# A change to a kernel

A Trainium2 kernel in raw Bass. Each change is traced through the code before it is run; then its result is given, and at the end why.

## The inputs

The reference program's inputs, by name, type and shape:

~~~text
L0_attn_x: float32 [4, 1024, 128]
L0_attn_Wq: float32 [128, 128]
L0_attn_bq: float32 [128]
L0_attn_Wk: float32 [128, 128]
L0_attn_bk: float32 [128]
L0_attn_Wv: float32 [128, 128]
L0_attn_bv: float32 [128]
L0_attn_Wo: float32 [128, 128]
L0_attn_bo: float32 [128]
L0_attn_rel_emb: float32 [32, 16]
L0_ffn_q_node_w: float32 [15, 128]
L0_ffn_q_node_b: float32 [15]
L0_ffn_q_w1: float32 [16, 128, 64]
L0_ffn_q_b1: float32 [16, 64]
L0_ffn_q_w2: float32 [16, 64, 128]
L0_ffn_q_b2: float32 [16, 128]
L0_ffn_k_node_w: float32 [15, 128]
L0_ffn_k_node_b: float32 [15]
L0_ffn_k_w1: float32 [16, 128, 64]
L0_ffn_k_b1: float32 [16, 64]
L0_ffn_k_w2: float32 [16, 64, 128]
L0_ffn_k_b2: float32 [16, 128]
L0_ffn_v_node_w: float32 [15, 128]
L0_ffn_v_node_b: float32 [15]
L0_ffn_v_w1: float32 [16, 128, 64]
L0_ffn_v_b1: float32 [16, 64]
L0_ffn_v_w2: float32 [16, 64, 128]
L0_ffn_v_b2: float32 [16, 128]
L1_attn_Wq: float32 [128, 128]
L1_attn_Wk: float32 [128, 128]
L1_attn_Wv: float32 [128, 128]
L1_ffn_W_r: float32 [128, 128]
L1_ffn_W_k: float32 [128, 128]
L1_ffn_W_v: float32 [128, 128]
L1_ffn_mu_r: float32 [128]
L1_ffn_mu_k: float32 [128]
~~~

## The kernel

This version passes the check below. Parts that the changes do not touch are left out, as marked.

~~~python
from contextlib import ExitStack
import concourse.bass as bass
from concourse import mybir
ALU = mybir.AluOpType
ACT = mybir.ActivationFunctionType
AXX = mybir.AxisListType.X
F32, F32R = mybir.dt.float32, mybir.dt.float32r
BF16 = mybir.dt.bfloat16
P = 128
B = 4
T = 1024
D = 128
HEADS = 16
HD = D // HEADS
NT = B * T // P
TPB = T // P
CH = 512
TPC = CH // P
CPB = T // CH
NCH = B * T // CH
EPS = 1e-5
# ... lines 22 to 40 left out
PAIRS = 6
# ... lines 42 to 48 left out
class Mem:
    def __init__(self, nc, ctx, tag):
        self.nc, self.ctx, self.tag = nc, ctx, tag
    def sb(self, name, shape, dt=F32):
        return self.ctx.enter_context(self.nc.sbuf_tensor(f"{self.tag}_{name}", shape, dt))
    def ps(self, name, shape, dt=F32):
        return self.ctx.enter_context(self.nc.psum_tensor(f"{self.tag}_{name}", shape, dt))
# ... lines 56 to 107 stand in the diff
        for t in range(TPC):
            last = pe.transpose(out[:, t * P:(t + 1) * P], self.xn[:, c % 2, t, :], identf[:, :])
        last.then_inc(self.xn_turned, 1)
def project_heads(nc, m, g, w, ins=None):
    first = ins is not None
    norm = Norm(m, g["x"])
# ... lines 114 to 117 left out
    psT = [m.ps(f"psT{u}", [P, CH]) for u in range(2)]
    psQK = [m.ps(f"psQK{u}", [P, 2, CH]) for u in range(2)]
    psV = [m.ps(f"psV{u}", [P, CH]) for u in range(2)]
# ... lines 121 to 124 left out
    if first:
        squares = ["L0_attn_Wq", "L0_attn_Wk", "L0_attn_Wv", "L0_attn_Wo", "L1_ffn_W_r", "L1_ffn_W_k", "L1_ffn_W_v"]
        wnat = m.sb("wnat", [P, 7, D])
        nodes_nat = m.sb("nodes_nat", [FF * NODES, D])
# ... lines 129 to 144 left out
    with nc.Block() as block:
        @block.sync
        def _(sp):
            def load_x(c):
                src = bass.AP(ins["L0_attn_x"].tensor, c * CH * D, [[D, P], [P * D, TPC], [1, D]])
                sp.dma_start(g["x"][:, c * TPC:(c + 1) * TPC, :], src).then_inc(x_loaded[c], 16)
            def opening():
# ... lines 152 to 154 left out
                for i in range(4):
                    sp.dma_start(wnat[:, i, :], ins[squares[i]]).then_inc(heads_loaded, 16)
                load_x(1)
                for i in range(4, 7):
                    sp.dma_start(wnat[:, i, :], ins[squares[i]]).then_inc(rest_loaded, 16)
# ... lines 160 to 167 left out
                for half in (0, HALF):
                    sp.dma_start(g["masks"][HALF - half:P - half, 1, :, :], g["masks"][half:half + HALF, 0, :, :]).then_inc(masks_swapped, 16)
# ... lines 170 to 175 left out
            def store(c, part, ready):
                sp.wait_ge(ready, 2 * c + 2)
                u = c % BUFS
                at = c // CPB * (PAIRS * P * T) + c % CPB * CH
# ... lines 180 to 199 left out
        def _(dve):
# ... lines 201 to 216 left out
            def values(c):
# ... lines 218 to 220 left out
                if first:
                    bv = g["bv"][:, :]
                    bv = bass.AP(bv.tensor, bv.offset, [list(bv.ap[0]), [0, TPC], [HD, HEADS], [1, HD]])
                    dve.tensor_tensor(v_all, vin, bv, ALU.add).then_inc(v_taken, 1)
# ... lines 225 to 233 left out
            for k in range(NCH + 2):
                if k < NCH:
                    norm.refine(dve, k)
                if k == 0 and first:
                    dve.wait_ge(heads_turned, 1)
                    dve.tensor_copy(g["w_a"][:, :, :], psQK[1][:, 0, :].rearrange("p (i d) -> p i d", d=D)).then_inc(heads_copied, 1)
# ... lines 240 to 245 left out
        def _(pool):
            if first:
                pool.memset(g["identf"][:, :], 0.0).then_inc(made, 1)
# ... lines 249 to 260 left out
            def bias(c):
                if c == 0:
                    pool.wait_ge(bo_loaded, 16)
                pool.wait_ge(norm.xn_ready, c + 1)
                xs = g["x"][:, c * TPC:(c + 1) * TPC, :]
                pool.tensor_tensor(xs, xs, g["bo"][:, :].unsqueeze(1).to_broadcast([P, TPC, D]), ALU.add).then_inc(x_biased, 1)
# ... lines 267 to 274 left out
        def _(act):
            def turned(c):
                act.wait_ge(norm.xn_turned, c + 1)
                if c >= 2:
                    act.wait_ge(v_done, c - 1)
                act.activation(xnT[:, c % 2, :], psT[c % 2][:, :], ACT.Copy).then_inc(xnT_ready, 1)
            def high(c, i):
# ... lines 282 to 285 left out
                if first:
                    act.activation(out, src, ACT.Identity, bias=g["bias_qk"][:, i:i + 1]).then_inc(hi_ready, 1)
                else:
                    act.activation(out, src, ACT.Copy, scale=HEAD_SCALE if i == 0 else 1.0).then_inc(hi_ready, 1)
            def middle(c, i):
                act.wait_ge(rest_ready, 2 * c + i + 1)
                act.activation(parts[c % BUFS][:, i, 1, :], rest[:, c % 2, i, :], ACT.Copy).then_inc(mid_ready, 1)
            if first:
# ... lines 294 to 298 left out
                act.activation(erow[:, :], psV[1][0:HEADS, 0:ERW], ACT.Exp, scale=HEAD_SCALE).then_inc(erow_ready, 1)
            norm.take_root(act, 0)
            for k in range(NCH + 2):
# ... lines 302 to 309 left out
                if k == 0 and first:
                    act.wait_ge(rest_turned, 1)
                    act.activation(g["w_d"][:, :, :], psQK[1][:, 1, 0:3 * D].rearrange("p (i d) -> p i d", d=D), ACT.Copy).then_inc(rest_copied, 1)
                    act.activation(g["node_wT"][:, 0:FF * NODES], psQK[1][:, 1, 3 * D:3 * D + FF * NODES], ACT.Copy).then_inc(rest_copied, 1)
# ... lines 314 to 321 left out
        def _(pe):
            def turn(c):
                if c >= 2:
                    pe.wait_ge(xnT_ready, c - 1)
                norm.turn(pe, c, psT[c % 2], g["identf"])
            def project(c):
                pe.wait_ge(xnT_ready, c + 1)
                if c == 0 and first:
                    pe.wait_ge(heads_copied, 1)
                if c == 1 and first:
                    pe.wait_ge(rest_copied, 2)
                    pe.wait_ge(erow_ready, 1)
                for i in range(2):
                    if c >= 2:
                        pe.wait_ge(rest_ready, 2 * (c - 2) + i + 1)
                    pe.matmul(psQK[c % 2][:, i, :], w[:, i, :], xnT[:, c % 2, :], start=True, stop=True).then_inc(qk_done, 1)
                if c >= 2:
                    pe.wait_ge(v_taken, c - 1)
                for t in range(TPC):
                    last = pe.matmul(psV[c % 2][:, t * D:(t + 1) * D], xnT[:, c % 2, t * P:(t + 1) * P], w[:, 2, :], start=True, stop=True)
                last.then_inc(v_done, 1)
# ... lines 343 to 351 left out
            if first:
# ... lines 353 to 355 left out
                pe.transpose(psQK[1][:, 1, 3 * D:3 * D + FF * NODES], nodes_nat[:, :], g["identf"][0:FF * NODES, 0:FF * NODES]).then_inc(rest_turned, 1)
# ... lines 357 to 360 left out
class Ring:
    def __init__(self, order, heads, banks):
        self.order, self.heads, self.banks = order, heads, banks
# ... lines 364 to 373 left out
def load_parts(sp, tile, src, n, done):
    at = (n % B) * PAIRS * P * T + (n // B) * HD * T
    for r in (0, HALF):
        sp.dma_start(tile[r:r + PROWS, :], bass.AP(src.tensor, at, [[P * T, PAIRS], [T, HD], [1, T]])).then_inc(done, 16)
# ... lines 378 to 382 left out
def attend_causal(nc, m, g):
# ... lines 384 to 397 left out
    def place(kb, qb):
        for unit, pieces in enumerate(PIECES):
            at = unit * CH
# ... lines 401 to 428 left out
    with nc.Block() as block:
# ... lines 430 to 460 left out
        def _(dve):
            for u in range(BUFS):
                dve.memset(kS[u][:, :], 1.0).then_inc(cleared, 1)
            for n in range(NG):
                p = n % 2
                for i, blocks in enumerate(MAXIMA):
                    dve.wait_ge(maxima_done, n * NM + i + 1)
                    at = 0
# ... lines 469 to 481 left out
                dve.tensor_scalar(nm[:, p, 0, :], mx[:, p, :], -1.0, None, ALU.mult).then_inc(nm_hi, 1)
                dve.wait_ge(nm_hi, n + 1)
                dve.scalar_tensor_tensor(nm[:, p, 1, :], mx[:, p, :], -1.0, nm[:, p, 0, :], ALU.mult, ALU.subtract).then_inc(nm_ready, 1)
        @block.gpsimd
        def _(pool):
# ... lines 487 to 498 left out
            for n in range(NG):
                pr = probs[n % 2]
                for kb, unit in zip(NEAR_ORDER, NEAR_AFTER):
# ... lines 502 to 504 left out
                    pool.tensor_tensor(pr[:, a:a + w], pr[:, a:a + w], bass.AP(eb.tensor, eb.offset + NEAR - 1, [list(eb.ap[0]), [-1, w]]),
                                       ALU.mult).then_inc(near_done, 1)
# ... lines 507 to 509 left out
        def _(act):
            def take_rows(n):
# ... lines 512 to 514 left out
                act.activation(mrow[n % 2][:, :], ring.bank(ring.rows(n))[0:SHIFTS * TPB, 0:P], ACT.Copy).then_inc(slot_taken, 1)
            def take_o(n):
# ... lines 517 to 519 left out
                act.activation(oT[n % 2][:, :], psO[:, 0:2 * P], ACT.Copy).then_inc(o_taken, 1)
# ... lines 521 to 537 left out
        def _(pe):
# ... lines 539 to 542 left out
            def maxima(n, i):
# ... lines 544 to 550 left out
                ps = psM[k % 2]
                at = 0
# ... lines 553 to 573 left out
            def scores(n, unit):
# ... lines 575 to 579 left out
                ps, r = ring.bank(i), ring.row(i)
                at = 0
# ... lines 582 to 638 left out
def attend_full(nc, m, g):
# ... lines 640 to 666 left out
    with nc.Block() as block:
# ... lines 668 to 708 left out
        def _(pool):
# ... lines 710 to 732 left out
            for n in range(NG):
# ... lines 734 to 736 left out
                for kb in range(TPB):
                    pool.wait_ge(slot_taken, ring.index(n, (kb, kb * P // CH)) + 1)
                    pool.tensor_tensor(masked[n % 2][:, kb, :], probs[n % 2][:, kb, kb * P:(kb + 1) * P], g["tri"][:, 0:P],
                                       ALU.mult).then_inc(near_done, 1)
        @block.scalar
        def _(act):
            def take_rows(n):
# ... lines 744 to 746 left out
                act.activation(mrow[n % 2][:, :], ring.bank(ring.rows(n))[0:SHIFTS * TPB, 0:P], ACT.Copy).then_inc(slot_taken, 1)
            def take_o(n):
# ... lines 749 to 751 left out
                act.activation(oT[n % 2][:, :], psO[:, 0:2 * P], ACT.Copy).then_inc(o_taken, 1)
# ... lines 753 to 770 left out
        def _(pe):
# ... lines 772 to 802 left out
            def values(n, kb):
# ... lines 804 to 825 left out
                if kb in (3, 7):
                    half = kb // 4
# ... lines 828 to 876 left out
class Gather:
    def __init__(self, nc, m, g):
        self.g = g
        self.den, self.rden = m.sb("den", [P, B, P]), m.sb("rden", [P, B, P])
        self.num = [m.sb(f"num{i}", [P, T]) for i in range(2)]
        self.inv = [m.sb(f"inv{i}", [P, T]) for i in range(2)]
        self.den_loaded = [m.sem(f"den_loaded{b}") for b in range(B)]
        self.rden_stored = [m.sem(f"rden_stored{b}") for b in range(B)]
        self.loaded = [m.sem(f"heads_loaded{b}") for b in range(B)]
        self.rden_ready, self.att_ready = m.sem("rden_ready"), m.sem("att_ready")
# ... lines 887 to 889 left out
    def divide(self, pool, c, att):
        b = c // CPB
        if c % CPB == 0:
            pool.wait_ge(self.loaded[b], 32)
        num, inv = (t[b % 2][:, :] for t in (self.num, self.inv))
        at, step = (0, 2 * P) if c % CPB == 0 else ((TPC - 1) * 2 * P + P, -2 * P)
        num, inv = (bass.AP(t.tensor, t.offset + at, [list(t.ap[0]), [step, TPC], [1, P]]) for t in (num, inv))
        pool.tensor_tensor(att.rearrange("p (t w) -> p t w", w=P), num, inv, ALU.mult).then_inc(self.att_ready, 1)
# ... lines 898 to 916 left out
    def load_num(self, sp, b):
        o = self.g["o_dram"].tensor
        sp.dma_start(self.num[b % 2][:, :], bass.AP(o, b * (VW * T), [[B * VW * T, HEADS], [T, HD], [1, T]])).then_inc(self.loaded[b], 16)
    def load_inv(self, sp, b):
        sp.wait_ge(self.rden_stored[b], 16)
# ... lines 922 to 929 stand in the diff
    limit = m.sb("limit", [P, NN])
    bits = m.sb("bits", [P, 2, TPC, NN, 2], BF16)
    way = [m.sb(f"way{d}", [P, TPC * TREES, 2 ** (d + 1)], BF16) for d in range(1, DEPTH - 1)]
    sel = m.sb("sel", [P, 2, TPC, SELROW], BF16)
    b2f, b2d = m.sb("b2f", [P, FF, D]), m.sb("b2d", [P, FF, D])
    b2s = m.sb("b2s", [P, PARTS, FF, D], BF16)
    psY = [m.ps(f"psY{u}", [P, TPC, D]) for u in range(2)]
    psT = [m.ps(f"psT{u}", [P, CH]) for u in range(2)]
    psN = [m.ps(f"psN{u}", [P, TPC, NN]) for u in range(2)]
    psL = [m.ps(f"psL{u}", [P, CH], BF16) for u in range(2)]
    projected, added, limit_ready = m.sem("projected"), m.sem("added"), m.sem("limit_ready")
# ... lines 941 to 949 left out
    with nc.Block() as block:
        @block.sync
        def _(sp):
# ... lines 953 to 959 left out
            gather.load(sp)
# ... lines 961 to 965 left out
            gather.load_rest(sp, 2)
            load_weights(1)
            gather.load_rest(sp, 3)
# ... lines 969 to 982 left out
        def _(pool):
            def divide(c):
                if c >= AHEAD:
                    pool.wait_ge(projected, c - AHEAD + 1)
                gather.divide(pool, c, att[:, c % AHEAD, :])
# ... lines 988 to 997 left out
            def split_second_bias():
# ... lines 999 to 1007 left out
                for i, (rows, at, part) in enumerate(((slice(0, SELROW), 0, 0), (slice(SELROW, P), 0, 1), (slice(SELROW, P), 1, 2))):
                    pool.wait_ge(b2p_done, i + 1)
                    pool.tensor_copy(g["b2p"][rows, at, :, :], b2s[rows, part, :, :]).then_inc(b2p_done, 1)
                pool.wait_ge(b2p_done, 4)
            pool.memset(b2f[:, :, :], 0.0).then_inc(b2_cleared, 1)
            for c in range(AHEAD):
                divide(c)
            for k in range(NCH):
                if k + AHEAD < NCH:
                    divide(k + AHEAD)
# ... lines 1018 to 1023 left out
        def _(dve):
            def add(c):
                xs = g["x"][:, c * TPC:(c + 1) * TPC, :]
                dve.wait_ge(projected, c + 1)
                dve.tensor_tensor(xs, psY[c % 2][:, :, :], xs, ALU.add).then_inc(added, 1)
                dve.wait_ge(added, c + 1)
                norm.statistics(dve, c)
            def route(c):
                u = c % 2
                dve.wait_ge(noded, c + 1)
                if c >= 2:
                    dve.wait_ge(sel_ready, c - 1)
                for side, op in ((1, ALU.is_ge), (0, ALU.is_lt)):
                    dve.tensor_tensor(bits[:, u, :, :, side], psN[u][:, :, :], limit[:, :].unsqueeze(1).to_broadcast([P, TPC, NN]), op).then_inc(bits_ready, 1)
                dve.wait_ge(bits_ready, 2 * c + 2)
                taken = bits[:, u, :, :, :]
                def turns(d):
                    return bass.AP(taken.tensor, taken.offset + 2 * (2 ** d - 1), [list(taken.ap[0]), [2 * NODES, TPC * TREES], [2, 2 ** d], [1, 2]])
                def reached(t, step, count):
                    return bass.AP(t.tensor, t.offset, [list(t.ap[0]), [step, TPC * TREES], [1, count], [0, 2]])
                def children(t):
                    return t.rearrange("p k (n s) -> p k n s", s=2)
                if c >= 1:
                    dve.wait_ge(way_ready[1], c)
                dve.tensor_tensor(children(way[0][:, :, :]), reached(taken, 2 * NODES, 2), turns(1), ALU.mult).then_inc(way_ready[0], 1)
                dve.wait_ge(way_ready[0], c + 1)
                if c >= 1:
                    dve.wait_ge(sel_ready, c)
                dve.tensor_tensor(children(way[1][:, :, :]), reached(way[0][:, :, :], 4, 4), turns(2), ALU.mult).then_inc(way_ready[1], 1)
                dve.wait_ge(way_ready[1], c + 1)
                if c >= 2:
                    dve.wait_ge(sel_turned, c - 1)
                leaf = sel[:, u, :, :].rearrange("p t (f n s) -> p (t f) n s", f=TREES, s=2)
                dve.tensor_tensor(leaf, reached(way[1][:, :, :], 8, 8), turns(3), ALU.mult).then_inc(sel_ready, 1)
            for b in range(B):
# ... lines 1059 to 1071 stand in the diff
                act.wait_ge(norm.xn_turned, c + 1)
                if c >= 2:
                    act.wait_ge(noded, c - 1)
                    act.wait_ge(low_done, c - 1)
                act.activation(xnT[:, c % 2, :], psT[c % 2][:, :], ACT.Copy).then_inc(xnT_ready, 1)
                act.activation(g["x_hi"][:, c * CH:(c + 1) * CH], psT[c % 2][:, :], ACT.Copy).then_inc(high_ready, 1)
            def selected(c):
                act.wait_ge(sel_turned, c + 1)
# ... lines 1080 to 1094 stand in the diff
                pe.wait_ge(gather.att_ready, c + 1)
                if c >= 2:
                    pe.wait_ge(added, c - 1)
                for t in range(TPC):
                    last = pe.matmul(psY[c % 2][:, t, :], att[:, c % AHEAD, t * P:(t + 1) * P], g["w_a"][:, 3, :], start=True, stop=True)
                last.then_inc(projected, 1)
            def turn(c):
                if c >= 2:
                    pe.wait_ge(high_ready, c - 1)
                norm.turn(pe, c, psT[c % 2], g["identf"])
            def nodes(c):
                pe.wait_ge(xnT_ready, c + 1)
                if c >= 2:
                    pe.wait_ge(bits_ready, 2 * (c - 1))
                for t in range(TPC):
                    last = pe.matmul(psN[c % 2][:, t, :], xnT[:, c % 2, t * P:(t + 1) * P], g["node_wT"][:, :], start=True, stop=True)
                last.then_inc(noded, 1)
            def select(c):
                pe.wait_ge(sel_ready, c + 1)
                if c >= 2:
                    pe.wait_ge(sel_taken, c - 1)
                for t in range(TPC):
                    for r in (0, SELROW):
                        last = pe.transpose(psL[c % 2][r:r + SELROW, t * P:(t + 1) * P], sel[:, c % 2, t, :], g["identb"][:, :], tile_position=(0, r))
# ... lines 1119 to 1133 stand in the diff
    LAG = 3
    CHUNKS = FF * NCH
    TILES = CHUNKS * HID
    hid = [m.sb(f"hid{i}", [P, CH]) for i in range(NT_)]
    hid_hi = [m.sb(f"hid_hi{i}", [P, CH], F32R) for i in range(NH)]
# ... lines 1139 to 1143 left out
    psH = [m.ps(f"psH{i}", [P, CH]) for i in range(NP)]
    psO = [m.ps(f"psO{i}", [P, CH]) for i in range(2)]
    psV = m.ps("psV", [P, CH])
# ... lines 1147 to 1151 left out
    with nc.Block() as block:
# ... lines 1153 to 1173 left out
        def _(pe):
            def hidden(n):
# ... lines 1176 to 1183 left out
                ps = psH[n % NP]
                pe.matmul(ps[:, :], w1_hi[:, rows], g["x_hi"][:, toks], start=True, stop=False)
                pe.matmul(ps[:, :], w1_hi[:, rows], g["x_lo"][:, toks], start=False, stop=False)
                pe.matmul(ps[:, :], w1_lo[:, rows], g["x_hi"][:, toks], start=False, stop=True).then_inc(hidden_done, 1)
            def output(n):
# ... lines 1189 to 1192 left out
                ps = psO[c % 2]
# ... lines 1194 to 1196 left out
                pe.matmul(ps[:, :], w2_hi[:, rows], hid_hi[n % NH][:, :], start=i == 0, stop=False)
# ... lines 1198 to 1202 left out
                pe.matmul(ps[:, :], w2_hi[:, rows], hid_lo[n % NH][:, :], start=False, stop=i == HID - 1).then_inc(used, 1)
            def turn(k):
                pe.wait_ge(out_taken, (FF - 1) * NCH + k + 1)
                if k >= 1:
                    pe.wait_ge(v_taken, k)
                for t in range(TPC):
                    last = pe.transpose(psV[:, t * P:(t + 1) * P], vT[:, t * P:(t + 1) * P], g["identf"][:, :])
                last.then_inc(v_turned, 1)
# ... lines 1211 to 1220 left out
        def _(act):
            def take(c):
                f, k = c // NCH, c % NCH
                act.wait_ge(used, (c + 1) * HID)
                if f < FF - 1:
                    act.activation(g["qkT"][:, f, k * CH:(k + 1) * CH], psO[c % 2][:, :], ACT.Copy).then_inc(out_taken, 1)
                else:
                    if k >= 1:
                        act.wait_ge(v_turned, k)
                    act.activation(vT[:, :], psO[c % 2][:, :], ACT.Copy).then_inc(out_taken, 1)
            def keep(k):
                act.wait_ge(v_turned, k + 1)
                act.activation(g["v_tok"][:, k * TPC:(k + 1) * TPC, :], psV[:, :].rearrange("p (t d) -> p t d", t=TPC), ACT.Copy).then_inc(v_taken, 1)
            for n in range(TILES):
# ... lines 1235 to 1237 left out
                act.activation(hid_hi[n % NH][:, :], hid[n % NT_][:, :], ACT.Relu).then_inc(hi_ready, 1)
# ... lines 1239 to 1246 left out
        def _(dve):
            def choose(n):
# ... lines 1249 to 1256 left out
                dve.scalar_tensor_tensor(hid[n % NT_][:, :], psH[n % NP][:, :], g["b1"][:, f, i:i + 1], chosen[d % NM][:, e, :],
                                         ALU.add, ALU.mult).then_inc(hid_ready, 1)
# ... lines 1259 to 1269 left out
def attend_wide(nc, m, g):
# ... lines 1271 to 1273 left out
    turned = [m.sb(f"turned{i}", [P, T]) for i in range(2)]
    mx, nmx, den, rden = m.sb("mx", [P, 2]), m.sb("nmx", [P, 2]), m.sb("den", [P, 2]), m.sb("rden", [P, 2])
    psS = [m.ps(f"psS{i}", [P, T]) for i in range(2)]
    psT = m.ps("psT", [P, 2, CH])
    psY = m.ps("psY", [P, CH])
    q_staged, scored, max_taken, shift_ready = m.sem("q_staged"), m.sem("scored"), m.sem("max_taken"), m.sem("shift_ready")
    exp_done, flipped, valued, added, rden_ready = (m.sem(n) for n in ("exp_done", "flipped", "valued", "added", "rden_ready"))
# ... lines 1281 to 1285 left out
    with nc.Block() as block:
        @block.tensor
        def _(pe):
# ... lines 1289 to 1298 left out
            def turn(b, qb, first):
                n = b * TPB + qb
                pe.wait_ge(exp_done, n + 1)
                for h in range(2):
                    if not first or qb:
                        pe.wait_ge(flip_taken[h], n)
                    for k in range(4):
                        kb = 4 * h + k
                        last = pe.transpose(psT[:, h, k * P:(k + 1) * P], probs[qb % 2][:, kb * P:(kb + 1) * P], g["identf"][:, :])
                    last.then_inc(flipped, 1)
            def value(b, qb, first):
                n = b * TPB + qb
                if not first or qb:
                    pe.wait_ge(added, n)
# ... lines 1313 to 1336 left out
        def _(dve):
            def body(b, first):
                def shift(qb):
# ... lines 1340 to 1346 left out
                    dve.tensor_scalar(nmx[:, p:p + 1], mx[:, p:p + 1], -SC, None, ALU.mult).then_inc(shift_ready, 1)
                def flip(qb):
                    n = b * TPB + qb
                    dve.wait_ge(flipped, 2 * n + 2)
                    dve.tensor_copy(turned[qb % 2][:, CH:T], psT[:, 1, :]).then_inc(flip_taken[1], 1)
                def finish(qb):
                    n = b * TPB + qb
                    p = qb % 2
                    if not first or qb >= 1:
                        dve.wait_ge(added, n)
# ... lines 1357 to 1359 left out
                    dve.scalar_tensor_tensor(g["x"][:, b * TPB + qb, :], psY[:, 0:D], rden[:, p:p + 1], g["x"][:, b * TPB + qb, :],
                                             ALU.mult, ALU.add).then_inc(added, 1)
                shift(0)
                shift(1)
                for qb in range(TPB):
                    flip(qb)
                    if qb + 2 < TPB:
                        shift(qb + 2)
# ... lines 1368 to 1370 left out
        def _(act):
            def body(b, first):
                def exponentials(qb):
                    n = b * TPB + qb
                    p = qb % 2
                    act.wait_ge(shift_ready, n + 1)
# ... lines 1377 to 1379 left out
                    act.activation(probs[p][:, :], psS[p][:, :], ACT.Exp, bias=nmx[:, p:p + 1], scale=SC,
                                   accum_out=den[:, p:p + 1]).then_inc(exp_done, 1)
                exponentials(0)
                for qb in range(TPB):
                    n = b * TPB + qb
                    act.wait_ge(flipped, 2 * n + 1)
                    if not first or qb >= 2:
                        act.wait_ge(valued, n - 1)
                    act.activation(turned[qb % 2][:, 0:CH], psT[:, 0, :], ACT.Copy).then_inc(flip_taken[0], 1)
                    if qb + 1 < TPB:
# ... lines 1390 to 1397 stand in the diff
    prev = m.sb("prev", [P, 2, 2, CH])
    mix = m.sb("mix", [P, 2, 2, CH])
# ... lines 1400 to 1412 stand in the diff
        return c // CPB, c % CPB * CH
    with nc.Block() as block:
        @block.sync
        def _(sp):
            gather.load(sp)
            gather.load_rest(sp, 2)
            gather.load_rest(sp, 3)
            for c in range(NCH):
                sp.wait_ge(out_ready, c + 1)
                dst = bass.AP(out.tensor, c * (CH * D), [[D, P], [P * D, TPC], [1, D]])
# ... lines 1423 to 1426 left out
        def _(pool):
            def divide(c):
                if c >= AHEAD:
                    pool.wait_ge(att_turned, c - AHEAD + 1)
                gather.divide(pool, c, att[:, c % AHEAD, :])
            def squares(c):
                u = c % 2
                pool.wait_ge(relu_done, c + 1)
                if c >= 2:
                    pool.wait_ge(wide_done, c - 1)
                pool.tensor_tensor(kact[:, u, :], krelu[:, u, :], krelu[:, u, :], ALU.mult).then_inc(kact_ready, 1)
            def result(c):
                u = c % 2
                pool.wait_ge(gated_ready, c + 1)
                if c >= 2:
# ... lines 1442 to 1467 stand in the diff
                    last = dve.scalar_tensor_tensor(mix[:, u, i, :], xT[:, b, 1 + at:1 + at + CH], g["mu"][:, i:i + 1], prev[:, u, i, :],
                                                    ALU.mult, ALU.add)
                last.then_inc(mix_ready, 1)
            def gated_values(c):
                u = c % 2
                dve.wait_ge(gate_ready, c + 1)
                dve.wait_ge(wide_done, c + 1)
                if c >= 2:
                    dve.wait_ge(out_ready, c - 1)
                dve.tensor_tensor(gated[:, u, :], psV[u][:, :], gate[:, u, :], ALU.mult).then_inc(gated_ready, 1)
            dve.tensor_scalar(omm[:, :], g["mu"][:, :], -1.0, 1.0, ALU.mult, ALU.add).then_inc(mu_ready, 1)
            dve.memset(xT[:, :, 0:1], 0.0).then_inc(edges_ready, 1)
# ... lines 1480 to 1501 stand in the diff
                    act.wait_ge(mu_ready, 1)
# ... lines 1503 to 1558 stand in the diff
                pe.wait_ge(kact_ready, c + 1)
                if c >= 2:
                    pe.wait_ge(gated_ready, c - 1)
# ... lines 1562 to 1578 stand in the diff
        gm = Mem(nc, ctx, "g")
        g = {
            "x": gm.sb("x", [P, NT, D]),
            "identf": gm.sb("identf", [P, P]), "identb": gm.sb("identb", [P, P], BF16),
            "w_a": gm.sb("w_a", [P, 4, D]), "w_c": gm.sb("w_c", [P, 3, D]), "w_d": gm.sb("w_d", [P, 3, D]),
            "node_wT": gm.sb("node_wT", [P, TREES * NODES]), "node_b": gm.sb("node_b", [P, TREES * NODES]),
            "bias_qk": gm.sb("bias_qk", [P, 2]), "bv": gm.sb("bv", [P, D]), "bo": gm.sb("bo", [P, D]),
# ... lines 1586 to 1597 left out
        g["w1"], g["w2"] = gm.sb("w1", [P, FF, LEAVES * LW]), gm.sb("w2", [P, FF, HID, D])
        g["b2p"] = gm.sb("b2p", [P, 2, FF, D], BF16)
# ... lines 1600 to 1608 left out
        with ExitStack() as two:
            m2 = Mem(nc, two, "two")
            g["x_hi"], g["x_lo"] = m2.sb("x_hi", [P, B * T], F32R), m2.sb("x_lo", [P, B * T], F32R)
            g["qkT"], g["v_tok"] = m2.sb("qkT", [P, 2, B * T]), m2.sb("v_tok", [P, NT, D])
            g["wp"] = [[m2.sb(f"w{k + 1}{part}", [P, LEAVES * LW], F32R) for part in ("hi", "lo")] for k in range(2)]
            phase("route", add_projected, ins)
            phase("trees", trees)
            phase("wide", attend_wide)
# ... lines 1617 to 1654 left out
~~~

## The check

Each version is built for the chip and then run in the instruction-level simulator with its race detector on. The run must end, and the outputs must be finite and agree with the reference within bounds. A version can fail by a data race, a semaphore race, a deadlock, NaN or inf, wrong values, a read of memory that it has not written, or a refusal by the build. The simulator fills memory that was never written with NaN and refuses most reads of bytes that still belong to an earlier tile. The race detector takes semaphore waits and drains, with what follows from them, as order. Queue order serves between TensorE's matmuls and transposes, except in the row-tile case below; on another engine it does not order a compute instruction's write after an earlier compute instruction's read, whatever the distance. It also counts as data races, when nothing orders them, two engines on one PSUM bank and 32-partition quadrant, reads included; two matmuls from different row tiles of one tiling mode into one bank and quadrant; and two Pool instructions in which different Q7 cores both read or both write the same 16 partitions, the cores being counted from each operand's start partition. A wait on an engine's compute instruction covers its earlier compute instructions. Most reads of SBUF or PSUM bytes last written under another tensor's name are refused, padding included.

## Change 1, to the kernel above

~~~diff
--- before.py
+++ after.py
@@ -56,52 +56,53 @@
     def sem(self, name):
         return self.nc.alloc_semaphore(name=f"{self.tag}_{name}")
 class Norm:
-    def __init__(self, m, x):
-        self.x = x
-        self.stats, self.mv = m.sb("stats", [P, 2, TPC, 6]), m.sb("mv", [P, 2, TPC, 2])
-        self.var, self.root = m.sb("var", [P, 2, TPC]), m.sb("root", [P, 2, TPC])
-        self.inv, self.half = m.sb("inv", [P, 2, TPC]), m.sb("half", [P, 2, TPC])
-        self.shift, self.xn = m.sb("shift", [P, 2, TPC]), m.sb("xn", [P, 2, TPC, D])
+    def __init__(self, m, x, group=1):
+        self.x, self.group = x, group
+        cols = group * TPC
+        self.stats, self.mv = m.sb("stats", [P, 2, TPC, 6]), m.sb("mv", [P, 2, cols, 2])
+        self.var, self.root = m.sb("var", [P, 2, cols]), m.sb("root", [P, 2, cols])
+        self.inv, self.half = m.sb("inv", [P, 2, cols]), m.sb("half", [P, 2, cols])
+        self.shift, self.xn = m.sb("shift", [P, 2, cols]), m.sb("xn", [P, 2, TPC, D])
         self.stats_done, self.means_done, self.var_ready = m.sem("stats_done"), m.sem("means_done"), m.sem("var_ready")
         self.root_ready, self.inverted, self.halved = m.sem("root_ready"), m.sem("inverted"), m.sem("halved")
         self.scaled, self.inv_ready, self.shift_ready = m.sem("scaled"), m.sem("inv_ready"), m.sem("shift_ready")
         self.xn_ready, self.xn_turned = m.sem("xn_ready"), m.sem("xn_turned")
     def statistics(self, dve, c):
-        u = c % 2
+        j, at = c // self.group, c % self.group * TPC
         for t in range(TPC):
-            dve.bn_stats(self.stats[:, u, t, :], self.x[:, c * TPC + t, :]).then_inc(self.stats_done, 1)
+            dve.bn_stats(self.stats[:, c % 2, t, :], self.x[:, c * TPC + t, :]).then_inc(self.stats_done, 1)
         dve.wait_ge(self.stats_done, (c + 1) * TPC)
         for t in range(TPC):
-            dve.bn_aggr(self.mv[:, u, t, :], self.stats[:, u, t, :]).then_inc(self.means_done, 1)
-        dve.wait_ge(self.means_done, (c + 1) * TPC)
-        dve.tensor_scalar(self.var[:, u, :], self.mv[:, u, :, 1], EPS, None, ALU.add).then_inc(self.var_ready, 1)
-    def take_root(self, act, c):
-        u = c % 2
-        act.wait_ge(self.var_ready, c + 1)
-        act.activation(self.root[:, u, :], self.var[:, u, :], ACT.Sqrt).then_inc(self.root_ready, 1)
-    def refine(self, dve, c):
-        u = c % 2
+            dve.bn_aggr(self.mv[:, j % 2, at + t, :], self.stats[:, c % 2, t, :]).then_inc(self.means_done, 1)
+        if c % self.group == self.group - 1:
+            dve.wait_ge(self.means_done, (c + 1) * TPC)
+            dve.tensor_scalar(self.var[:, j % 2, :], self.mv[:, j % 2, :, 1], EPS, None, ALU.add).then_inc(self.var_ready, 1)
+    def take_root(self, act, j):
+        act.wait_ge(self.var_ready, j + 1)
+        act.activation(self.root[:, j % 2, :], self.var[:, j % 2, :], ACT.Sqrt).then_inc(self.root_ready, 1)
+    def refine(self, dve, j):
+        u = j % 2
         r, t = self.inv[:, u, :], self.half[:, u, :]
-        if c >= 2:
-            dve.wait_ge(self.xn_ready, c - 1)
-        dve.wait_ge(self.root_ready, c + 1)
+        if j >= 2:
+            dve.wait_ge(self.xn_ready, (j - 1) * self.group)
+        dve.wait_ge(self.root_ready, j + 1)
         dve.reciprocal(r, self.root[:, u, :]).then_inc(self.inverted, 1)
-        dve.wait_ge(self.inverted, c + 1)
+        dve.wait_ge(self.inverted, j + 1)
         dve.scalar_tensor_tensor(t, r, -0.5, r, ALU.mult, ALU.mult).then_inc(self.halved, 1)
-        dve.wait_ge(self.halved, c + 1)
+        dve.wait_ge(self.halved, j + 1)
         dve.tensor_tensor(t, t, self.var[:, u, :], ALU.mult).then_inc(self.scaled, 1)
-        dve.wait_ge(self.scaled, c + 1)
+        dve.wait_ge(self.scaled, j + 1)
         dve.scalar_tensor_tensor(r, t, 1.5, r, ALU.add, ALU.mult).then_inc(self.inv_ready, 1)
-        dve.wait_ge(self.inv_ready, c + 1)
+        dve.wait_ge(self.inv_ready, j + 1)
         dve.scalar_tensor_tensor(self.shift[:, u, :], self.mv[:, u, :, 0], -1.0, r, ALU.mult, ALU.mult).then_inc(self.shift_ready, 1)
     def apply(self, act, c):
-        u = c % 2
-        act.wait_ge(self.shift_ready, c + 1)
+        u, j, at = c % 2, c // self.group, c % self.group * TPC
+        act.wait_ge(self.shift_ready, j + 1)
         if c >= 2:
             act.wait_ge(self.xn_turned, c - 1)
         for t in range(TPC):
             last = act.activation(self.xn[:, u, t, :], self.x[:, c * TPC + t, :], ACT.Identity,
-                                  bias=self.shift[:, u, t:t + 1], scale=self.inv[:, u, t:t + 1])
+                                  bias=self.shift[:, j % 2, at + t:at + t + 1], scale=self.inv[:, j % 2, at + t:at + t + 1])
         last.then_inc(self.xn_ready, 1)
     def turn(self, pe, c, out, identf):
         pe.wait_ge(self.xn_ready, c + 1)
@@ -922,8 +923,8 @@
         r = self.g["r_dram"].tensor
         sp.dma_start(self.inv[b % 2][:, :], bass.AP(r, b * T, [[B * T, HEADS], [0, HD], [1, T]])).then_inc(self.loaded[b], 16)
 def add_projected(nc, m, g, ins):
-    norm, gather = Norm(m, g["x"]), Gather(nc, m, g)
-    AHEAD = 3
+    norm, gather = Norm(m, g["x"], 2), Gather(nc, m, g)
+    AHEAD = 4
     NN = TREES * NODES
     att = m.sb("att", [P, AHEAD, CH])
     xnT = m.sb("xnT", [P, 2, CH])
@@ -1059,13 +1060,16 @@
                 gather.reciprocal(dve, b)
             dve.wait_ge(limit_ready, 1)
             add(0)
-            for k in range(NCH + 1):
-                if k < NCH:
-                    norm.refine(dve, k)
-                if k + 1 < NCH:
-                    add(k + 1)
-                if k >= 1:
-                    route(k - 1)
+            add(1)
+            for j in range(NCH // 2 + 1):
+                if 2 * j < NCH:
+                    norm.refine(dve, j)
+                for c in (2 * j + 2, 2 * j + 3):
+                    if c < NCH:
+                        add(c)
+                for c in (2 * j - 2, 2 * j - 1):
+                    if c >= 0:
+                        route(c)
         @block.scalar
         def _(act):
             def turned(c):
@@ -1080,15 +1084,17 @@
                 act.activation(g["selT"][:, c * CH:(c + 1) * CH], psL[c % 2][:, :], ACT.Copy).then_inc(sel_taken, 1)
             act.activation(limit[:, :], g["node_b"][:, :], ACT.Copy, scale=-1.0).then_inc(limit_ready, 1)
             norm.take_root(act, 0)
-            for k in range(NCH + 1):
-                if k < NCH:
-                    norm.apply(act, k)
-                if k + 1 < NCH:
-                    norm.take_root(act, k + 1)
-                if k < NCH:
-                    turned(k)
-                if k >= 1:
-                    selected(k - 1)
+            for j in range(NCH // 2 + 1):
+                if 2 * j < NCH:
+                    norm.apply(act, 2 * j)
+                    norm.apply(act, 2 * j + 1)
+                    turned(2 * j)
+                    turned(2 * j + 1)
+                if 2 * j + 2 < NCH:
+                    norm.take_root(act, j + 1)
+                if j >= 1:
+                    selected(2 * j - 2)
+                    selected(2 * j - 1)
         @block.tensor
         def _(pe):
             def project(c):
@@ -1119,15 +1125,18 @@
                 last.then_inc(sel_turned, 1)
             project(0)
             project(1)
-            for k in range(NCH + 1):
-                if k < NCH:
-                    turn(k)
-                if k + 2 < NCH:
-                    project(k + 2)
-                if k < NCH:
-                    nodes(k)
-                if k >= 1:
-                    select(k - 1)
+            for j in range(NCH // 2 + 1):
+                for c in (2 * j, 2 * j + 1):
+                    if c < NCH:
+                        turn(c)
+                for c in (2 * j, 2 * j + 1):
+                    if c + 2 < NCH:
+                        project(c + 2)
+                    if c < NCH:
+                        nodes(c)
+                for c in (2 * j - 2, 2 * j - 1):
+                    if c >= 0:
+                        select(c)
 def trees(nc, m, g):
     NH, NT_, NM, NP = 4, 3, 3, 5
     HALF_HID = HID // 2
@@ -1390,8 +1399,8 @@
                         exponentials(qb + 1)
             batches(act, body)
 def finish_layers(nc, m, g, out):
-    norm, gather = Norm(m, g["x"]), Gather(nc, m, g)
-    AHEAD = 3
+    norm, gather = Norm(m, g["x"], 2), Gather(nc, m, g)
+    AHEAD = 4
     att = m.sb("att", [P, AHEAD, CH])
     xT = m.sb("xT", [P, B, 1 + T])
     omm = m.sb("omm", [P, 2])
@@ -1400,13 +1409,13 @@
     krelu, kact = m.sb("krelu", [P, 2, CH]), m.sb("kact", [P, 2, CH])
     gate, gated = m.sb("gate", [P, 2, CH]), m.sb("gated", [P, 2, CH])
     res = m.sb("res", [P, 2, TPC, D])
-    psA = [m.ps(f"psA{u}", [P, TPC, D]) for u in range(2)]
-    psT = [m.ps(f"psT{u}", [P, CH]) for u in range(2)]
-    psK, psR = m.ps("psK", [P, CH]), m.ps("psR", [P, CH])
+    psA, psT = m.ps("psA", [P, TPC, D]), m.ps("psT", [P, CH])
+    psK = [m.ps(f"psK{u}", [P, CH]) for u in range(2)]
+    psR = [m.ps(f"psR{u}", [P, CH]) for u in range(2)]
     psV = [m.ps(f"psV{u}", [P, CH]) for u in range(2)]
-    names = ["att_turned", "added", "xT_ready", "edges_ready", "mu_ready", "prev_ready", "mix_ready", "keys_done",
+    names = ["att_turned", "added", "xT_ready", "edges_ready", "mu_ready", "prev_r_ready", "prev_k_ready", "mix_ready", "keys_done",
              "relu_done", "kact_ready", "gates_done", "gate_ready", "wide_done", "gated_ready", "out_ready"]
-    (att_turned, added, xT_ready, edges_ready, mu_ready, prev_ready, mix_ready, keys_done,
+    (att_turned, added, xT_ready, edges_ready, mu_ready, prev_r_ready, prev_k_ready, mix_ready, keys_done,
      relu_done, kact_ready, gates_done, gate_ready, wide_done, gated_ready, out_ready) = (m.sem(n) for n in names)
     out_stored = [m.sem(f"out_stored{u}") for u in range(2)]
     def span(c):
@@ -1442,26 +1451,41 @@
                     pool.wait_ge(out_stored[u], (c // 2) * 16)
                 pool.tensor_tensor(res[:, u, :, :], gated[:, u, :].rearrange("p (t d) -> p t d", d=D), g["x"][:, c * TPC:(c + 1) * TPC, :],
                                    ALU.add).then_inc(out_ready, 1)
+            def earlier_r(c):
+                b, at = span(c)
+                pool.wait_ge(xT_ready, c + 1)
+                if c == 0:
+                    pool.wait_ge(mu_ready, 1)
+                    pool.wait_ge(edges_ready, 1)
+                if c >= 2:
+                    pool.wait_ge(mix_ready, c - 1)
+                pool.tensor_scalar(prev[:, c % 2, 0, :], xT[:, b, at:at + CH], omm[:, 0:1], None, ALU.mult).then_inc(prev_r_ready, 1)
             for c in range(AHEAD):
                 divide(c)
-            for k in range(NCH + 3):
-                if k + AHEAD < NCH:
-                    divide(k + AHEAD)
-                if 0 <= k - 2 < NCH:
-                    squares(k - 2)
-                if 0 <= k - 3 < NCH:
-                    result(k - 3)
+            for j in range(NCH // 2 + 1):
+                for c in (2 * j, 2 * j + 1):
+                    if c >= 2:
+                        squares(c - 2)
+                    if c < NCH:
+                        earlier_r(c)
+                for c in (2 * j + AHEAD, 2 * j + AHEAD + 1):
+                    if c < NCH:
+                        divide(c)
+                for c in (2 * j - 2, 2 * j - 1):
+                    if c >= 0:
+                        result(c)
         @block.vector
         def _(dve):
             def add(c):
                 xs = g["x"][:, c * TPC:(c + 1) * TPC, :]
                 dve.wait_ge(att_turned, c + 1)
-                dve.tensor_tensor(xs, psA[c % 2][:, :, :], xs, ALU.add).then_inc(added, 1)
+                dve.tensor_tensor(xs, psA[:, :, :], xs, ALU.add).then_inc(added, 1)
                 dve.wait_ge(added, c + 1)
                 norm.statistics(dve, c)
             def mixes(c):
                 u, (b, at) = c % 2, span(c)
-                dve.wait_ge(prev_ready, c + 1)
+                dve.wait_ge(prev_r_ready, c + 1)
+                dve.wait_ge(prev_k_ready, c + 1)
                 if c >= 2:
                     dve.wait_ge(gates_done, c - 1)
                 for i in range(2):
@@ -1480,22 +1504,26 @@
             for b in range(B):
                 gather.reciprocal(dve, b)
             add(0)
-            for k in range(NCH + 3):
-                if k < NCH:
-                    norm.refine(dve, k)
-                if k + 1 < NCH:
-                    add(k + 1)
-                if 0 <= k - 1 < NCH:
-                    mixes(k - 1)
-                if 0 <= k - 3 < NCH:
-                    gated_values(k - 3)
+            add(1)
+            for j in range(NCH // 2 + 1):
+                if 2 * j < NCH:
+                    norm.refine(dve, j)
+                for c in (2 * j + 2, 2 * j + 3):
+                    if c < NCH:
+                        add(c)
+                for c in (2 * j - 2, 2 * j - 1):
+                    if c >= 0:
+                        gated_values(c)
+                for c in (2 * j, 2 * j + 1):
+                    if c < NCH:
+                        mixes(c)
         @block.scalar
         def _(act):
             def turned(c):
                 b, at = span(c)
                 act.wait_ge(norm.xn_turned, c + 1)
-                act.activation(xT[:, b, 1 + at:1 + at + CH], psT[c % 2][:, :], ACT.Copy).then_inc(xT_ready, 1)
-            def earlier(c):
+                act.activation(xT[:, b, 1 + at:1 + at + CH], psT[:, :], ACT.Copy).then_inc(xT_ready, 1)
+            def earlier_k(c):
                 b, at = span(c)
                 act.wait_ge(xT_ready, c + 1)
                 if c == 0:
@@ -1503,56 +1531,56 @@
                     act.wait_ge(edges_ready, 1)
                 if c >= 2:
                     act.wait_ge(mix_ready, c - 1)
-                for i in range(2):
-                    last = act.activation(prev[:, c % 2, i, :], xT[:, b, at:at + CH], ACT.Copy, scale=omm[:, i:i + 1])
-                last.then_inc(prev_ready, 1)
+                act.activation(prev[:, c % 2, 1, :], xT[:, b, at:at + CH], ACT.Copy, scale=omm[:, 1:2]).then_inc(prev_k_ready, 1)
             def relu(c):
                 act.wait_ge(keys_done, c + 1)
                 if c >= 2:
                     act.wait_ge(kact_ready, c - 1)
-                act.activation(krelu[:, c % 2, :], psK[:, :], ACT.Relu).then_inc(relu_done, 1)
+                act.activation(krelu[:, c % 2, :], psK[c % 2][:, :], ACT.Relu).then_inc(relu_done, 1)
             def sigmoid(c):
                 act.wait_ge(gates_done, c + 1)
                 if c >= 2:
                     act.wait_ge(gated_ready, c - 1)
-                act.activation(gate[:, c % 2, :], psR[:, :], ACT.Sigmoid).then_inc(gate_ready, 1)
+                act.activation(gate[:, c % 2, :], psR[c % 2][:, :], ACT.Sigmoid).then_inc(gate_ready, 1)
             norm.take_root(act, 0)
-            for k in range(NCH + 2):
-                if k < NCH:
-                    norm.apply(act, k)
-                if 0 <= k - 2 < NCH:
-                    relu(k - 2)
-                if k + 1 < NCH:
-                    norm.take_root(act, k + 1)
-                if k < NCH:
-                    turned(k)
-                if 0 <= k - 2 < NCH:
-                    sigmoid(k - 2)
-                if k < NCH:
-                    earlier(k)
+            for j in range(NCH // 2 + 1):
+                if 2 * j < NCH:
+                    norm.apply(act, 2 * j)
+                    norm.apply(act, 2 * j + 1)
+                for c in (2 * j, 2 * j + 1):
+                    if c >= 2:
+                        relu(c - 2)
+                    if c < NCH:
+                        turned(c)
+                        earlier_k(c)
+                if j >= 1:
+                    sigmoid(2 * j - 2)
+                    sigmoid(2 * j - 1)
+                if 2 * j + 2 < NCH:
+                    norm.take_root(act, j + 1)
         @block.tensor
         def _(pe):
             def untransposed(c):
                 pe.wait_ge(gather.att_ready, c + 1)
-                if c >= 2:
-                    pe.wait_ge(added, c - 1)
+                if c >= 1:
+                    pe.wait_ge(added, c)
                 for t in range(TPC):
-                    last = pe.transpose(psA[c % 2][:, t, :], att[:, c % AHEAD, t * P:(t + 1) * P], g["identf"][:, :])
+                    last = pe.transpose(psA[:, t, :], att[:, c % AHEAD, t * P:(t + 1) * P], g["identf"][:, :])
                 last.then_inc(att_turned, 1)
             def turn(c):
-                if c >= 2:
-                    pe.wait_ge(xT_ready, c - 1)
-                norm.turn(pe, c, psT[c % 2], g["identf"])
+                if c >= 1:
+                    pe.wait_ge(xT_ready, c)
+                norm.turn(pe, c, psT, g["identf"])
             def keys(c):
                 u = c % 2
                 pe.wait_ge(mix_ready, c + 1)
-                if c >= 1:
-                    pe.wait_ge(relu_done, c)
-                pe.matmul(psK[:, :], g["w_d"][:, 1, :], mix[:, u, 1, :], start=True, stop=True).then_inc(keys_done, 1)
-                if c >= 1:
-                    pe.wait_ge(gate_ready, c)
+                if c >= 2:
+                    pe.wait_ge(relu_done, c - 1)
+                pe.matmul(psK[c % 2][:, :], g["w_d"][:, 1, :], mix[:, u, 1, :], start=True, stop=True).then_inc(keys_done, 1)
+                if c >= 2:
+                    pe.wait_ge(gate_ready, c - 1)
                 for t in range(TPC):
-                    last = pe.matmul(psR[:, t * P:(t + 1) * P], mix[:, u, 0, t * P:(t + 1) * P], g["w_d"][:, 0, :], start=True, stop=True)
+                    last = pe.matmul(psR[u][:, t * P:(t + 1) * P], mix[:, u, 0, t * P:(t + 1) * P], g["w_d"][:, 0, :], start=True, stop=True)
                 last.then_inc(gates_done, 1)
             def wide(c):
                 u = c % 2
@@ -1562,17 +1590,23 @@
                 for t in range(TPC):
                     last = pe.matmul(psV[u][:, t * P:(t + 1) * P], kact[:, u, t * P:(t + 1) * P], g["w_d"][:, 2, :], start=True, stop=True)
                 last.then_inc(wide_done, 1)
-            untransposed(0)
-            untransposed(1)
-            for k in range(NCH + 2):
-                if k < NCH:
-                    turn(k)
-                if k + 2 < NCH:
-                    untransposed(k + 2)
-                if 0 <= k - 2 < NCH:
-                    wide(k - 2)
-                if 0 <= k - 1 < NCH:
-                    keys(k - 1)
+            for c in range(3):
+                untransposed(c)
+            for j in range(NCH // 2 + 1):
+                if 2 * j < NCH:
+                    turn(2 * j)
+                if 2 * j + 3 < NCH:
+                    untransposed(2 * j + 3)
+                if 2 * j < NCH:
+                    turn(2 * j + 1)
+                if j >= 1:
+                    wide(2 * j - 2)
+                    wide(2 * j - 1)
+                if 2 * j < NCH:
+                    keys(2 * j)
+                    keys(2 * j + 1)
+                if 2 * j + 4 < NCH:
+                    untransposed(2 * j + 4)
 def build(nc, ins, out, phases=99):
     ctx = ExitStack()
     with ctx:
~~~

### Trace

1. The diff, hunk by hunk.
 - `Norm` gains `group`; `mv`, `var`, `root`, `inv`, `half` and `shift` widen to `group * TPC` columns, two slots by `j % 2`; `stats` and `xn` stay per chunk. `var_ready` through `shift_ready` count groups; `stats_done` and `means_done` rise by TPC per chunk, and `xn_ready` and `xn_turned` count chunks.
 - `add_projected`: group 2, `AHEAD` 3 to 4 (`att` one slot more), and pair loops on Vector, Scalar and Tensor.
 - `finish_layers`: group 2, `AHEAD` 4; `psA` and `psT` become single, `psK` and `psR` double; `prev_ready` splits into `prev_r_ready` (Pool, new `earlier_r`) and `prev_k_ready` (Scalar); pair loops on all four engines.

2. Constants: NT = 32, TPC = 4, CPB = 2, NCH = 8, so j runs 0 to 4. `project_heads` keeps group 1: j = c, at = 0, and `c % 1 == 0` always holds, so its tiles and counts are as before.

3. PSUM in `finish_layers`: before, psA 2, psT 2, psK, psR and psV 2 make 8 banks of 2 KiB. After, 1 + 1 + 2 + 2 + 2 = 8. It fits exactly. SBUF growth is one `att` slot of 2048 bytes plus about 200 bytes of norm columns per phase; the total cannot be formed, because the other tensors are left out.

4. `Norm` slot reuse with group 2. Does `statistics` write `mv[:, j % 2]` while an older group's readers run? Group 2 (chunks 4, 5) overwrites slot 0, read by group 0's `var` and `shift` instructions, both on Vector.
 Queue order does not order a write after an earlier read here. `refine(1)` comes between: in the loop, j = 0 does refine(0), add(2), add(3); j = 1 does refine(1), then add(4). The shift of refine(0) must be known complete before add(4).
 refine(1) waits `root_ready >= 2` and then on its own Vector semaphores, such as `inv_ready >= 2`. That wait is on a Vector compute instruction issued after shift(0), and a wait on an engine's compute instruction covers its earlier compute instructions. Closed.

5. `var` slot 0 is rewritten at the end of add(5), after that same wait. Its Scalar reader take_root(0) was awaited by `root_ready >= 1`; its Vector reader `scaled` was awaited too. `root` slot 0 is written by take_root(2), which waits `var_ready >= 3`; reciprocal(0) was awaited on Vector earlier, so that carries over.
 `inv`, `half` and `shift` are rewritten in refine(2) after `xn_ready >= (2-1)*2 = 2`, meaning applies 0 and 1 are done, exactly the Scalar readers of group 0's `inv` and `shift`. `stats[:, c % 2]` in statistics(2) rewrites what bn_aggr(0) read; the `means_done >= 8` wait at chunk 1 covers it.
 For chunk 3 the slot-1 reader is bn_aggr(1), covered by the same 8. Chunk 4 reuses slot 0 read by bn_aggr(2), and `means_done >= 16` in chunk 3 covers it.
 `stats_done >= (c+1)*TPC` counts 4 per chunk, matching.
 `x` is updated by add(c+2) on other rows than apply(c) reads.

6. `add_projected`, first pair by hand.
 Tensor: project(0), project(1); j = 0: turn(0), turn(1), project(2), nodes(0), project(3), nodes(1). project(2) waits `added >= 1`, project(3) waits `added >= 2`: both done before j = 0. turn(0) needs xn_ready 1: apply(0) needs shift group 0, from refine(0), which follows add(0) and add(1), needing projected 2. Closed.
 nodes(0) needs xnT_ready 1, from Scalar's turned(0).
 j = 1: turn(2) waits high_ready 1, turn(3) waits 2; project(4) waits added 3; nodes(2) waits bits_ready 2, from route(0).
 Vector at j = 1: refine(1), add(4), add(5), route(0). add(5) waits projected 6, and project(5) follows nodes(2) on Tensor. nodes(2) waits `bits_ready >= 2*(c-1) = 2`, which only route(0) gives, after add(5).

7. Is this a cycle? The Tensor order at j = 1 comes from the diff: `for c in (2 * j, 2 * j + 1): if c + 2 < NCH: project(c + 2)` then `nodes(c)`. So project(4), nodes(2), project(5), nodes(3). In `nodes`: `if c >= 2: pe.wait_ge(bits_ready, 2 * (c - 1))`, at c = 2 a wait for 2. route increments `bits_ready` twice per chunk, so 2 means route(0) has run its compares.
 On Vector at j = 0: refine(0), add(2), add(3), and the `2*j-2` list gives -2 and -1, so no route. At j = 1 route(0) is issued after add(5). add(5) waits `dve.wait_ge(projected, 6)`; `projected` rises once per project, so 6 needs project(5), behind nodes(2) in the Tensor queue.
 Could a `bits_ready` increment come elsewhere? Printed code increments it only in `route`. Lines 941 to 949 and the like hold declarations. Does Tensor reorder matmuls? The Trainium skill's TensorE page states that matmuls start and complete in program order, and a semaphore wait holds the queue.
 Thus Tensor holds at nodes(2) for route(0), and Vector holds at add(5) for project(5). The cycle is certain.

8. Recheck against the old order for the same edges: old Tensor k = 2 had turn(2), project(4), nodes(2); old Vector k = 1 had refine(1), add(2), route(0), with add(3) only at k = 2. There nodes(2) found route(0) done, as add(2) needed only project(2). The new grouping moves route(0) behind add(5). The two queues are the only movers of these semaphores, so nothing outside breaks the hold.

9. Other places, briefly. Scalar at j = 1 applies 2 and 3 and turns both: turned(2) waits `noded >= 1` and low_done 1, with the low part's engine left out; noded 1 is given at j = 0. Pool's divide(c) waits `projected >= c - AHEAD + 1`, divide(4) on 1 and divide(5) on 2, so att_ready is not what starves project(5).

10. `finish_layers`, for new accesses. psA single: untransposed(c) waits `added >= c`, so the reader has gone. psT: turn(c) waits `xT_ready >= c`. earlier_r on Pool reads `xT` (SBUF) and writes `prev[:, u, 0]`, both legal for Pool, after `xT_ready`, `mu_ready` and `edges_ready`; reuse waits `mix_ready >= c-1`.
 Tensor at j = 0: untransposed(2) needs added 2, turn(0), untransposed(3) needs added 3, given by Vector's add(2) after refine(0). turn(1), keys(0), keys(1), untransposed(4). At Vector j = 0, add(3) needs untransposed(3), which waits for add(2) and Pool's divide(3) and stands behind turn(0), which needs refine(0). No early hold shows there. The phase comes after the hold above in any case.

11. Weighing: the PSUM count fits, norm slots are covered by waits, and no unordered access was found in the printed lines. The fault met first and on every schedule is in `add_projected`'s second pair: nodes(2) needs route(0), route(0) sits behind add(5), add(5) needs project(5), and project(5) sits behind nodes(2). The forecast is that the run stops there in a deadlock.

Verdict before the run: it deadlocks (chance of passing: 3 in 100).

### Result

The version deadlocked.

~~~text
DeadlockException: Deadlock detected!
simulate(): machine quiescent with 46 timeline(s) still parked — deadlock:
  core 0 I-12229: parked on SemWait { wait: SyncWait { sync_type: semaphore, id: 137, ant_name: Some("route_sel_taken"), wait_mode: sem_ge_imm, wait_value: Some(1), wait_reg: None }, receive_overhead_ns: 0 }
  core 0 I-12278: parked on SemWait { wait: SyncWait { sync_type: semaphore, id: 129, ant_name: Some("route_high_ready"), wait_mode: sem_ge_imm, wait_value: Some(5), wait_reg: None }, receive_overhead_ns: 35 }
  core 0 I-12408: parked on SemWait { wait: SyncWait { sync_type: semaphore, id: 125, ant_name: Some("route_projected"), wait_mode: sem_ge_imm, wait_value: Some(6), wait_reg: None }, receive_overhead_ns: 7 }
[cut]
~~~

## Trying a fix

Step 7 found it. `route_projected` at 6 is Vector's `add(5)`, whose `project(5)` stands behind `nodes(2)`. `route_high_ready` at 5 and `route_sel_taken` at 1 are likely Pool and Sync waits in left-out lines, starved downstream. The cut list shows no `bits_ready` wait.

~~~diff
--- before.py
+++ after.py
@@ -1133,4 +1133,5 @@
                     if c + 2 < NCH:
                         project(c + 2)
+                for c in (2 * j, 2 * j + 1):
                     if c < NCH:
                         nodes(c)
~~~

Both projects of a pair now precede its nodes. `project(5)` needs only `added` at 4 and `att_ready` at 6, so `add(5)` ends, `route(0)` runs and `nodes(2)` gets its count; chunks 6 and 7 repeat this. Counts, banks and slots stay. Traced by hand, `finish_layers` closes too. The risks are left-out Pool and Sync waits, and a race in the later phase that the deadlock hid. Chance of passing: 86 in 100.

The patched version passed the check.

The pass bears out the cause and the hand trace of `finish_layers` in the simulator; the patched version was not run on a chip. The patch cures the fault and keeps the pair grouping; it gives up issuing a pair's first `nodes` before its second `project`. "likely Pool and Sync waits in left-out lines" guesses at unprinted code; the printed `turn(6)` and `select(2)` wait for the same counts.

## Why change 1 failed

The rule comes from the code: two in-order queues must not each hold, behind the wait that blocks it, the work that the other's blocking wait is for. Before the change Vector's full trips issued one `add` and then one `route`, so `route(0)` stood behind `add(2)` and before `add(3)`. The Trainium skill has matmuls start in program order, so a chip would hang too.

The trace in hindsight. The forecast was right, and for the cause the message supports. Steps 6 and 7 decided it, and step 8's comparison with the order before the change also holds.

False: step 10, "Tensor at j = 0: untransposed(2)"; that call stands before the loop, in `for c in range(3)`. Nothing there depends on it.

Step 7's "hold declarations" guesses at left-out lines, and step 9 leaves the low part's engine open; neither carries the finding. The result speaks against an outside `bits_ready` increment: `add(5)` did stay parked. The pass of the patched version bears out the step 3 bank count, and the norm slots in the simulator only.

To carry over. When loops on two engines are regrouped from single chunks to pairs, write out one steady trip of each queue side by side and check that no wait needs work that the other engine has queued behind a wait for something that the first queue issues only later. Work queued behind the second half is not a fault in itself: in the patched version `nodes(2)` still needs `route(0)` from behind `add(5)`, but `project(5)` now comes before `nodes(2)`.
